# A change to a kernel

A Trainium2 kernel in raw Bass. Each change is traced through the code before it is run; then its result is given, and at the end why.

## The inputs

From the reference program:

~~~python
kernel_name = 'mk_gnn_preln_d2_gnn_r16_5bac3f'
~~~

The reference program's inputs, by name, type and shape:

~~~text
x: float32 [3125, 64]
src: int32 [103125]
dst: int32 [103125]
edge_attr_64: float32 [103125, 64]
node_vec1: float32 [3125, 1]
node_vec1_n2: float32 [3125, 1]
L0_gnn_W1l: float32 [64, 320]
L0_gnn_b1l: float32 [320]
L0_gnn_W1r: float32 [64, 320]
L0_gnn_b1r: float32 [320]
L0_gnn_att1: float32 [5, 64]
L0_gnn_bias1: float32 [64]
L0_gnn_W2l: float32 [64, 320]
L0_gnn_b2l: float32 [320]
L0_gnn_W2r: float32 [64, 320]
L0_gnn_b2r: float32 [320]
L0_gnn_att2: float32 [5, 64]
L0_gnn_bias2: float32 [64]
L0_gnn_Wfc: float32 [64, 64]
L0_gnn_bfc: float32 [64]
L1_gnn_ps_w: float32 [1, 64]
~~~

## The kernel

This version passes the check below. Parts that the changes do not touch are left out, as marked.

~~~python
from contextlib import ExitStack
import numpy as np
import concourse.bass as bass
from concourse import mybir
P = 128
N = 3125
E = 103125
F = 64
H = 5
HF = H * F
WN = 25
W = N // WN
# ... lines 13 to 18 stand in the diff
ROWP = ROW + 1
ZQ = [P, P, ZC - 2 * P]
# ... lines 21 to 23 left out
U = 4
S = 6
# ... lines 26 to 33 left out
KX = 3 * WN
KO = KX + 1
BIG = 1.0e30
# ... lines 37 to 42 left out
AX = mybir.AxisListType
# ... lines 44 to 52 left out
def shape_constants():
# ... lines 54 to 56 left out
    def put(name, value):
        c, w = at[name]
        a[:, c:c + w] = value
    head = np.arange(HW)[None, :] // WN
    node = np.arange(HW)[None, :] % WN
    put("ident", p == np.arange(P)[None, :])
    put("before", p < np.arange(P)[None, :])
# ... lines 64 to 73 stand in the diff
    return a
def build_program(nc, x, src, dst, edge_attr, node_vec1, node_vec1_n2,
# ... lines 76 to 81 left out
    def sb(name, shape, dt=F32):
        return ctx.enter_context(nc.sbuf_tensor(name, shape, dt))
    def sem(name):
        return ctx.enter_context(nc.semaphore(name))
    def dram(name, shape, dt=F32):
        return nc.dram_tensor(name, shape, dt).ap()
    with ctx:
        gat_rows = [dram(f"gat_rows{l}", [N, ROWP]) for l in range(2)]
        dst_rows = [dram(f"dst_rows{l}", [W + 1, KX, ZC], BF16) for l in range(2)]
# ... lines 91 to 98 left out
        def const(name, rows=P):
            c, w = at[name]
            return cst[0:rows, c:c + w]
# ... lines 102 to 107 stand in the diff
        att_mat = sb("att_mat", [P, 2, 3, HW])
        bias_tmp = sb("bias_tmp", [F + 1, HF])
        lin_tmp = sb("lin_tmp", [F + 1, HF])
        lin_sum = sb("lin_sum", [F + 1, H])
        bl_cols = sb("bl_cols", [F, 2, H])
        bias_col = sb("bias_col", [F, 2])
        out_bias = sb("out_bias", [F, 2])
# ... lines 115 to 117 left out
        early_b = sb("early_b", [P, S * U * ROWP])
# ... lines 119 to 146 left out
        xs = sb("xs", [CN, NC, F])
        xc_buf, xq_buf = sb("xc_buf", [P, NC * F]), sb("xq_buf", [P, NC * F])
        xc = xc_buf[0:CN, :].rearrange("p (c f) -> p c f", f=F)
        xq = xq_buf[0:CN, :].rearrange("p (c f) -> p c f", f=F)
        st = sb("st", [CN, 4, NC])
# ... lines 152 to 165 stand in the diff
        acc = acc_buf[0:HW, :].rearrange("p (w f) -> p w f", f=F + 1)
        acc2 = early_a[0:WN, :].rearrange("p (w f) -> p w f", f=F)
        resid = early_b[0:WN, 0:W * F].rearrange("p (w f) -> p w f", f=F)
# ... lines 169 to 185 left out
        scale = sb("scale", [HW, 2, U])
# ... lines 187 to 190 left out
        oh2 = sb("oh2", [P, U, WN])
        gate = sb("gate", [P, 2, U, WN])
        ps = ctx.enter_context(nc.psum_tensor("ps", [P, 8, 512], F32))
        loaded, phase = sem("loaded"), sem("phase")
        zeroed, weights_done = sem("zeroed"), sem("weights_done")
        counted, prefix_done, picked = sem("counted"), sem("prefix_done"), sem("picked")
        expanded, moved, expandedT, tab_ready, tab_stored = (
# ... lines 198 to 208 stand in the diff
                      "max_done1", "state_done0", "state_done1", "state_done2", "state_done3",
                      "nm_done0", "nm_done1", "p_half_done", "p_done", "scale_done", "p_turned", "p_e_done",
                      "sum_done", "acc_done0", "acc_done1", "acc_done2", "acc_done3"]
        es = {n: sem(n) for n in edge_names}
        gate_names = ["idx2_done", "prod_done", "pre_done", "pa_done", "oh2_done", "gate_done",
                      "sum2_done", "acc2_done0", "acc2_done1", "acc2_done2", "acc2_done3"]
        gs = {n: sem(n) for n in gate_names}
        gathered = [sem(f"gathered{u}") for u in range(S)]
        rel_loaded = [sem(f"rel_loaded{u}") for u in range(S)]
        dst_loaded = [sem(f"dst_loaded{u}") for u in range(S)]
        gathered2 = [sem(f"gathered2_{u}") for u in range(S)]
        ea_loaded = [sem(f"ea_loaded{u}") for u in range(S)]
        held_sp, held_pool, held_pe = sem("held_sp"), sem("held_pool"), sem("held_pe")
        final_done, feat_done, out_stored = sem("final_done"), sem("feat_done"), sem("out_stored")
        feat_stored, resid_loaded = sem("feat_stored"), sem("resid_loaded")
# ... lines 224 to 227 left out
        def hold(eng, semaphore, value):
            eng.wait_ge(semaphore, value)
            eng.sem_inc(held[eng], 1)
        def barrier(eng, n):
            eng.drain().then_inc(phase, 1)
            eng.wait_ge(phase, 5 * n)
        def logit_bank(u, hh):
            return (3, 4, 7)[(2 * u + hh) % 3]
        def window_regs(eng, engine_type, table, col, top):
            _, regs = nc.values_load_multi_w_load_instructions(
# ... lines 238 to 240 left out
        def edge_rounds(eng, layer, per_round, body):
            R = n_rounds(eng)
            with eng.Fori(0, R) as r:
                m_round = eng.snap((r + layer * R) * NIT + 1)
                per_round(r, eng.snap(m_round * S))
                def at_body(q):
                    m = eng.snap(m_round + q)
                    return q, eng.snap(m * S), m
                body(*at_body(0), True, False)
# ... lines 250 to 255 stand in the diff
            held[sp] = held_sp
            def load(dst_ap, src_ap):
                n_loads[0] += 16
                with nc.allow_non_contiguous_dma(reason="small weights and columns"):
                    sp.dma_start(dst_ap, src_ap).then_inc(loaded, 16)
# ... lines 261 to 290 left out
            for l in range(2):
                sp.dma_start(dst_rows[l][W], zero_rows[:, :]).then_inc(zero_stored, 16)
# ... lines 293 to 295 left out
            with sp.Fori(0, R) as r:
                hold(sp, tab_ready, r + 1)
                one = bass.ds(r, 1)
# ... lines 299 to 301 left out
                sp.dma_start(first_tab[one], first_o[:, :]).then_inc(tab_stored, 16)
                sp.dma_start(relT_tab[one].rearrange("a (g p) e -> (a p) g e", p=IP),
# ... lines 304 to 326 stand in the diff
                    ap = tab[one]
                    sp.dma_start(buf[:, :], ap.rearrange("a p i -> (a p) i") if len(ap.shape) == 3 else ap
                                 ).then_inc(tab_loaded[g], 16)
                hold(sp, tab_loaded[g], (r + 1) * (16 * len(bufs)))
            def edges(l):
                def per_round(r, k):
                    hold(sp, es["acc_done3"], k)
                    load_table(l, r, ((src_s, src_tab), (win_s, win_tab)))
                    cur[0] = r
                def body(q, k, m, is_first, is_last):
                    for u in range(S):
                        col = q * ITER + u * U
                        wins = window_regs(sp, mybir.EngineType.SP, win_s, col, W)
                        hold(sp, es["oh_done"], k + (u - S + 1))
                        sp.dma_start(rel_b[:, u, :],
                                     relT_tab[bass.ds(cur[0], 1), bass.ds(col, U), :].rearrange(
                                         "a i e -> (a i e)").partition_broadcast(KO)
                                     ).then_inc(rel_loaded[u], 16)
                        hold(sp, es["z_done2"], k + (u - S + 1))
                        for j in range(U):
                            sp.dma_start(dst_w[0:KX, u, j, :],
                                         dst_rows[l][bass.ds(wins[j], 1)].rearrange("a k z -> (a k) z")
                                         ).then_inc(dst_loaded[u], 16)
# ... lines 350 to 368 stand in the diff
            def body2(q, k, m, is_first, is_last):
                for u in range(S):
                    col = q * ITER + u * U
                    firsts = window_regs(sp, mybir.EngineType.SP, first_s, col, LAST)
                    hold(sp, gs["pre_done"], k + (u - S + 1))
                    for j in range(U):
                        sp.dma_start(ea[:, u, j, :], edge_attr[bass.ds(firsts[j], P), :]
# ... lines 376 to 378 left out
            sp.dma_start(out.rearrange("(w n) f -> n w f", n=WN), acc2[:, 0:W, :]).then_inc(out_stored, 16)
            sp.wait_ge(out_stored, 16)
        @block.gpsimd
        def _(pool):
            held[pool] = held_pool
            for s in list(es.values()) + list(gs.values()):
                pool.sem_inc(s, S)
            for ns in node_sem:
                for s in ns.values():
                    pool.sem_inc(s, 1)
            pool.wait_ge(counted, 2)
            barrier(pool, 1)
            def gathers(target, table, width, sems, done, used):
                def body(q, k, m, is_first, is_last):
                    for u in range(S):
                        pool.wait_ge(used, k + (u - S + 1))
                        hold(pool, done, k + (u + 1))
                        for j in range(U):
                            pool.indirect_dma_start(
                                out=target[:, u, j, :], out_offset=None, in_=table,
                                in_offset=bass.IndirectOffsetOnAxis(ap=idx[:, u, j:j + 1], axis=0)
# ... lines 400 to 411 stand in the diff
        def _(act):
            def root(n):
                act.wait_ge(var_done, n)
                act.activation(st[:, 2, :], st[:, 1, :], ACT.Sqrt).then_inc(sd_done, 1)
# ... lines 416 to 437 stand in the diff
                    act.copy(idx[:, u % S, :], src_s[:, bass.ds(table_col, U)]).then_inc(es["idx_done"], 1)
                def per_round(r, k):
                    act.wait_ge(tab_loaded[l], (r + 1) * 32)
                    for u in range(AHEAD):
                        make_idx(k, u, u * U)
                def exps(k, u, hh):
                    b = u % 2
                    act.wait_ge(es[f"nm_done{hh}"], k + (u + 1))
                    act.wait_ge(es["p_turned"], k + (u - 1))
                    for j in (2 * hh, 2 * hh + 1):
                        i = act.activation(p_T[:, b, j, :], ps[0:HW, logit_bank(u, hh), (j % 2) * P:(j % 2 + 1) * P], ACT.Exp,
                                           bias=nm[:, b, j:j + 1])
                    if hh == 0:
                        i.then_inc(es["p_half_done"], 1)
                    else:
                        i.then_inc(es["p_done"], 1)
                        act.wait_ge(es["acc_done3"], k + (u - 1))
                        act.activation(scale[:, b, :], dm[:, b, :], ACT.Exp).then_inc(es["scale_done"], 1)
                def copy_p(k, u):
                    act.wait_ge(es["p_turned"], k + (u + 1))
                    act.wait_ge(es["sum_done"], k + u)
                    act.copy(p_e[:, :, :].rearrange("p j k -> p (j k)"), ps[:, 5, 0:U * HW]
                             ).then_inc(es["p_e_done"], 1)
                def body(q, k, m, is_first, is_last):
                    for u in range(S + 2 if is_last else S):
                        b = u % 2
                        if u < S:
                            act.wait_ge(es["logit_done1"], k + (u - 1))
                            for z in range(2):
                                act.wait_ge(es[f"z_done{z}"], k + (u + 1))
                                act.activation(relu[:, b, z, :], ps[:, z, :], ACT.Relu
                                               ).then_inc(es[f"relu_done{z}"], 1)
                        if not (is_first and u < 2):
                            exps(k, u - 2, 1)
                            copy_p(k, u - 2)
                        if not (is_first and u < 1) and u <= S:
                            exps(k, u - 1, 0)
# ... lines 475 to 505 stand in the diff
            def per_round2(r, k):
# ... lines 507 to 509 left out
            def body2(q, k, m, is_first, is_last):
# ... lines 511 to 518 left out
        def _(pe):
            held[pe] = held_pe
            mm = pe.matmul
            ident = const("ident")
            def turn(o, i, rows_, start=True, stop=True):
                return mm(o, i, cst[0:rows_, at["ident"][0]:at["ident"][0] + rows_], start=start, stop=stop,
                          is_transpose=True)
# ... lines 526 to 528 left out
            mm(ps[:, 1, 0:1], const("ones"), cum[:, TC - 1:TC], start=True, stop=True).then_inc(prefix_done, 1)
            pe.wait_ge(counted, 2)
            R = n_rounds(pe)
            with pe.Fori(0, R) as r:
                for t in range(TC):
                    pe.wait_ge(picked, r * TC + (t + 1))
                    for a, lhs in enumerate((src_f[:, t, :], dst_f[:, t, 0:P], win_base[:, t, :],
                                             cst[:, at["tile_col"][0] + t:at["tile_col"][0] + t + 1])):
                        for hh in range(2):
                            m = mm(ps[0:P if a < 3 else 1, 2 * a + hh, 0:HALF], lhs,
# ... lines 539 to 541 left out
                for g in range(IG):
                    for t in range(TC):
                        m = mm(ps[0:IP, g // 3, (g % 3) * (P + 1):(g % 3 + 1) * (P + 1)],
# ... lines 545 to 577 stand in the diff
                    pe.wait_ge(dst_loaded[u], m_ * (16 * U))
# ... lines 579 to 616 left out
                def body(q, k, m, is_first, is_last):
                    for u in range(S + 2 if is_last else S):
                        lag1 = not (is_first and u < 1) and u <= S
                        lag2 = not (is_first and u < 2)
                        if u < S:
                            z_step(k, m, u)
                        if lag1:
                            logits(k, u - 1, 0)
                        if lag2:
                            turn_p(k, u - 2)
                        if lag1:
                            logits(k, u - 1, 1)
# ... lines 629 to 663 stand in the diff
                    pe.wait_ge(gathered2[u], m * (16 * U))
                    pe.wait_ge(gs["gate_done"], k + (u + 1))
                    pe.wait_ge(gs["acc2_done3"], k + (u - 1))
                    for j in range(U):
                        i = mm(ps[0:WN, b, j * F:(j + 1) * F], gate[:, b, j, :], feat_g[:, u, j, :],
# ... lines 669 to 672 left out
        def _(dve):
            TT, TS, STT, CP = dve.tensor_tensor, dve.tensor_scalar, dve.scalar_tensor_tensor, dve.tensor_copy
            def settle():
                dve.drain()
            dve.memset(src_i[:, TC - 1, :], 0)
            dve.memset(dst_i[:, TC - 1, :], -1)
# ... lines 679 to 686 stand in the diff
            dve.wait_ge(loaded, n_loads[0])
            CP(dst_f[:, :, 0:P], dst_i[:, :, :])
            CP(src_f[:, :, :], src_i[:, :, :])
            settle()
            TS(dst_y[:, :, :], dst_f[:, :, 0:P], 0.0, 1.0e6, ALU.is_lt, ALU.mult)
            dve.tensor_reduce(ext[:, 1, :], dst_f[:, :, 0:P], AX.X, ALU.max)
# ... lines 693 to 793 left out
            for l in range(2):
                TT(att_mat[:, l, 2, :], att_mat[:, l, 2, :], const("linsel"), ALU.add)
                STT(out_bias[:, l:l + 1], out_bias[:, l:l + 1], 1.0 / H, bias_col[:, l:l + 1], ALU.mult, ALU.add)
                for w_ext in (wl_ext, wr_ext):
                    TT(lin_tmp[:, :], w_ext[:, l, 0:HF], att_row[0:F + 1, l, :], ALU.mult)
                    settle()
                    dve.tensor_reduce(lin_sum[:, :], lin_tmp[:, :].rearrange("p (h f) -> p h f", h=H), AX.X, ALU.add)
                    settle()
# ... lines 802 to 810 stand in the diff
                TS(st[:, 0, :], st[:, 0, :], 1.0 / F, None, ALU.mult)
                settle()
                TT(xc[:, :, :], xs[:, :, :], st[:, 0, :].unsqueeze(2).to_broadcast([CN, NC, F]), ALU.subtract)
                settle()
                TT(xq[:, :, :], xc[:, :, :], xc[:, :, :], ALU.mult)
                settle()
                dve.tensor_reduce(st[:, 0, :], xq[:, :, :], AX.X, ALU.add)
                settle()
                TS(st[:, 1, :], st[:, 0, :], 1.0 / F, EPS, ALU.mult, ALU.add).then_inc(var_done, 1)
# ... lines 820 to 860 stand in the diff
                    dve.wait_ge(es["logit_done1"], k + (u - 2))
                    TS(oh[:, u % 3, :], rel_b[:, u % S, :], const("slot", KO), None, ALU.is_equal
                       ).then_inc(es["oh_done"], 1)
                def relu_last(k, u):
# ... lines 865 to 867 left out
                    TS(relu[0:n, u % 2, 2, :], ps[0:n, 2, :], 0.0, None, ALU.max).then_inc(es["relu_done2"], 1)
                def maxima(k, u, hh, wins):
# ... lines 870 to 877 left out
                    for j in (2 * hh, 2 * hh + 1):
# ... lines 879 to 885 left out
                        TT(state, m, state, ALU.min).then_inc(es[f"state_done{j}"], 1)
                def take_sums(k, u, wins):
                    dve.wait_ge(es["sum_done"], k + (u + 1))
                    dve.wait_ge(es["scale_done"], k + (u + 1))
                    for j in range(U):
                        a = acc[:, bass.ds(wins[j], 1), :].rearrange("p a f -> p (a f)")
                        dve.wait_ge(es[f"acc_done{(j - 1) % U}"], k + (u if j == 0 else u + 1))
                        STT(a, a, scale[:, u % 2, j:j + 1], ps[0:HW, 6, j * (F + 1):(j + 1) * (F + 1)],
                            ALU.mult, ALU.add).then_inc(es[f"acc_done{j}"], 1)
                def per_round(r, k):
                    dve.wait_ge(tab_loaded[l], (r + 1) * 32)
                def body(q, k, m, is_first, is_last):
                    col = q * ITER
                    if is_first:
                        one_hot(k, m, 0)
                        one_hot(k, m, 1)
                    wins = {}
                    for u in range(S + 2 if is_last else S):
                        lag1 = not (is_first and u < 1) and u <= S
                        lag2 = not (is_first and u < 2)
                        for v in (u - 2, u - 1):
                            if v not in wins and (not is_first or v >= 0) and v < S:
                                wins[v] = window_regs(dve, mybir.EngineType.DVE, win_s, col + v * U, W)
                        if u < S:
                            relu_last(k, u)
                        if lag1:
                            maxima(k, u - 1, 0, wins[u - 1])
                            maxima(k, u - 1, 1, wins[u - 1])
                        if lag2:
                            take_sums(k, u - 2, wins[u - 2])
                        if not (is_last and u + 2 >= S):
# ... lines 917 to 946 stand in the diff
            TT(xq[:, :, :], xc[:, :, :], st[:, 3, :].unsqueeze(2).to_broadcast([CN, NC, F]), ALU.mult)
            settle()
            TS(xq[:, :, :], xq[:, :, :], 0.0, None, ALU.max)
# ... lines 950 to 956 stand in the diff
                e = ea[:, u % S, :, :]
                TT(e, e, ps_row[:, :].unsqueeze(1).to_broadcast([P, U, F]), ALU.mult).then_inc(gs["prod_done"], 1)
                dve.wait_ge(gs["prod_done"], k + (u + 1))
                dve.tensor_reduce(pre[:, u % 2, :], e, AX.X, ALU.add).then_inc(gs["pre_done"], 1)
            def gates(k, u, col):
                TT(oh2[:, :, :], rel_s[:, bass.ds(col, U)].unsqueeze(2).to_broadcast([P, U, WN]),
# ... lines 963 to 967 left out
                TT(gate[:, u % 2, :, :], oh2[:, :, :], pa[:, u % 2, :].unsqueeze(2).to_broadcast([P, U, WN]),
                   ALU.mult).then_inc(gs["gate_done"], 1)
            def take_sums2(k, u, col):
                wins = window_regs(dve, mybir.EngineType.DVE, win_s, col, W)
                dve.wait_ge(gs["sum2_done"], k + (u + 1))
                for j in range(U):
                    a = acc2[:, bass.ds(wins[j], 1), :].rearrange("p a f -> p (a f)")
                    dve.wait_ge(gs[f"acc2_done{(j - 1) % U}"], k + (u if j == 0 else u + 1))
                    TT(a, a, ps[0:WN, u % 2, j * F:(j + 1) * F], ALU.add).then_inc(gs[f"acc2_done{j}"], 1)
# ... lines 977 to 994 left out
            TT(acc2[:, 0:W, :], acc2[:, 0:W, :], resid[:, :, :], ALU.add).then_inc(final_done, 1)
# ... lines 996 to 1012 left out
~~~

## The check

Each version is built for the chip and then run in the instruction-level simulator with its race detector on. The run must end, and the outputs must be finite and agree with the reference within bounds. A version can fail by a data race, a semaphore race, a deadlock, NaN or inf, wrong values, a read of memory that it has not written, or a refusal by the build. The simulator fills memory that was never written with NaN and refuses most reads of bytes that still belong to an earlier tile.

## Change 1, to the kernel above

~~~diff
--- before.py
+++ after.py
@@ -13,6 +13,7 @@
 HW = H * WN
 CN = 5 * WN
 NC = N // CN
+UC = 5
 LIN = 2 * H
 ZC = HF + LIN
 ROW = ZC + F + 1
@@ -64,10 +65,10 @@
     put("ones", 1.0)
     put("headmask", np.concatenate([(q * P + p) // F == head for q in range(3)], axis=1))
     put("linsel", 1.0 * (p - F == head) - 1.0 * (p - F - H == head))
-    put("outside", np.where((p < WN) & (p != node) | (p == KX), -BIG, 0.0))
+    put("outside", np.where((p % 3 == 0) & (p < KX) & (p // 3 != node) | (p == KX), -BIG, 0.0))
     put("nodesel", (p % WN == np.arange(WN)[None, :]) & (p < CN))
     put("winsel", p // WN == np.arange(5)[None, :])
-    put("slot", np.where(p < KX, p % WN, np.where(p == KX, WN, -7)))
+    put("slot", np.where(p <= KX, p // 3, -7))
     put("item_col", p + IP * np.arange(IG)[None, :])
     put("tile_col", p + P * np.arange(TC)[None, :])
     put("item_row", np.arange(ITEMS)[None, :])
@@ -102,6 +103,7 @@
         outside = sb("outside", [P, HW], BF16)
         wl_ext = sb("wl_ext", [F + 1, 2, ROW])
         wr_ext = sb("wr_ext", [F + 1, 2, ZC])
+        wlr_ext = sb("wlr_ext", [F + 1, 2, ZC])
         wfc_ext = sb("wfc_ext", [F + 1, F])
         att_row = sb("att_row", [P, 2, HF])
         att_col = sb("att_col", [P, 2, 3])
@@ -152,14 +154,15 @@
         cj = sb("cj", [CN, NC])
         ci = sb("ci", [WN, W])
         h_node = sb("h_node", [CN, F])
-        h_T = sb("h_T", [F + 1, CN])
-        row_o = sb("row_o", [CN, ROWP])
-        parts = sb("parts", [CN, 3, ZC], BF16)
+        h_T = sb("h_T", [F + 1, UC, CN])
+        row_o = early_b[0:CN, 0:UC * ROWP].rearrange("p (u k) -> p u k", u=UC)
+        parts = early_b[0:CN, UC * ROWP:UC * ROWP + UC * 3 * ZC // 2].bitcast(BF16).rearrange(
+            "p (u s z) -> p u s z", u=UC, s=3)
         rest = sb("rest", [CN, ZC])
         z_loop = sb("z_loop", [CN, HF])
-        s_loop = sb("s_loop", [CN, 3, H])
+        s_loop = sb("s_loop", [CN, 2, H])
         d_loop = sb("d_loop", [CN, H, WN])
-        inv_l = sb("inv_l", [HW, 5])
+        inv_l = sb("inv_l", [HW, UC, 5])
         mean_x = sb("mean_x", [HW, 5, F])
         mean_T = sb("mean_T", [F, 5, HW])
         neg_max = sb("neg_max", [HW, W + 1])
@@ -198,11 +201,13 @@
             sem("expanded"), sem("moved"), sem("expandedT"), sem("tab_ready"), sem("tab_stored"))
         var_done, sd_done = sem("var_done"), sem("sd_done")
         zero_stored = sem("zero_stored")
-        node_names = ["h_node_done", "h_turned", "h_T_done", "proj_done", "row_done", "parts_done",
-                      "loop_spread", "loop_turned", "loop_done", "stored",
-                      "mean_done", "mean_turned", "mean_T_done", "mixed", "fc_done", "resid_done"]
-        node_sem = [{n: sem(f"{n}{g}") for n in node_names} for g in range(3)]
-        node_dma = [sem(f"node_dma{l}") for l in range(2)]
+        project_names = ["h_T_done", "proj_done", "row_done", "hi_done", "rest_done", "mid_done",
+                         "parts_done", "loop_spread", "loop_turned", "loop_done"]
+        mean_names = ["mean_done", "mean_turned", "mean_T_done", "mixed"]
+        node_names = [["h_node_done", "h_turned"] + project_names, mean_names + project_names,
+                      mean_names + ["h_T_done", "fc_done", "resid_done"]]
+        node_sem = [{n: sem(f"{n}{g}") for n in node_names[g]} for g in range(3)]
+        node_dma = [[sem(f"node_dma{l}_{u}") for u in range(UC)] for l in range(2)]
         acc_init, tab_loaded = sem("acc_init"), [sem(f"tab_loaded{g}") for g in range(3)]
         edge_names = ["idx_done", "oh_done", "z_done0", "z_done1", "z_done2", "relu_done0",
                       "relu_done1", "relu_done2", "logit_done0", "logit_done1", "max_done0",
@@ -250,6 +255,11 @@
                 with eng.Fori(1, NIT - 1) as q:
                     body(*at_body(q), False, False)
                 body(*at_body(NIT - 1), False, True)
+        def chunk_bodies(eng, body):
+            body(0, 0, True, False)
+            with eng.Fori(1, NC // UC - 1) as i:
+                body(i, eng.snap(i * UC), False, False)
+            body(NC // UC - 1, NC - UC, False, True)
         block = ctx.enter_context(nc.Block())
         @block.sync
         def _(sp):
@@ -304,23 +314,30 @@
                              relT_o[:, :, :]).then_inc(tab_stored, 16)
                 hold(sp, tab_stored, (r + 1) * 80)
             barrier(sp, 1)
-            def store_projections(l, c):
+            def store_projections(l):
                 ns = node_sem[l]
-                hold(sp, ns["row_done"], c + 2)
-                sp.dma_start(gat_rows[l][bass.ds(c * CN, CN), :], row_o[:, :]).then_inc(node_dma[l], 16)
-                hold(sp, ns["parts_done"], c + 2)
-                for v in range(5):
-                    sp.dma_start(
-                        dst_rows[l][bass.ds(c * 5 + v, 1)].rearrange("a (s n) z -> (a n) s z", n=WN),
-                        parts[v * WN:(v + 1) * WN, :, :]).then_inc(node_dma[l], 16)
-                hold(sp, node_dma[l], (c + 1) * 96)
-                sp.sem_inc(ns["stored"], 1)
-            def start_state(l):
-                for h in range(H):
-                    sp.dma_start(acc[h * WN:(h + 1) * WN, 0:W, :],
-                                 gat_rows[l].rearrange("(w n) k -> n w k", n=WN)[:, :, ZC:ROW]
-                                 ).then_inc(acc_init, 16)
-                sp.wait_ge(acc_init, 16 * H * (l + 1))
+                def start_state(i, c, u):
+                    hold(sp, node_dma[l][u], (i + 1) * 32)
+                    src_ap = gat_rows[l][bass.ds((c + u) * CN, CN), ZC:ROW].rearrange("(w n) k -> n w k", n=WN)
+                    for h in range(H):
+                        sp.dma_start(acc[h * WN:(h + 1) * WN, bass.ds((c + u) * 5, 5), :], src_ap
+                                     ).then_inc(acc_init, 16)
+                def body(i, c, is_first, is_last):
+                    for u in range(UC):
+                        rows_at = bass.ds((c + u) * CN, CN)
+                        hold(sp, ns["row_done"], c + (u + 2))
+                        sp.dma_start(gat_rows[l][rows_at, :], row_o[:, u, :]).then_inc(node_dma[l][u], 16)
+                        hold(sp, ns["parts_done"], c + (u + 2))
+                        sp.dma_start(dst_rows[l].rearrange("w (n s) z -> (w n) s z", s=3)[rows_at],
+                                     parts[:, u, :, :]).then_inc(node_dma[l][u], 16)
+                        if u >= 1:
+                            start_state(i, c, u - 1)
+                        elif not is_first:
+                            start_state(i - 1, c - UC, UC - 1)
+                    if is_last:
+                        start_state(i, c, UC - 1)
+                chunk_bodies(sp, body)
+                sp.wait_ge(acc_init, 16 * H * NC * (l + 1))
             def load_table(g, r, bufs):
                 one = bass.ds(r, 1)
                 for buf, tab in bufs:
@@ -350,19 +367,16 @@
                 cur = [0]
                 edge_rounds(sp, l, per_round, body)
             for l in range(2):
-                with sp.Fori(0, NC) as c:
-                    store_projections(l, c)
-                barrier(sp, 2 + 3 * l)
-                start_state(l)
-                barrier(sp, 3 + 3 * l)
+                store_projections(l)
+                barrier(sp, 2 + 2 * l)
                 edges(l)
-                barrier(sp, 4 + 3 * l)
+                barrier(sp, 3 + 2 * l)
             sp.wait_ge(feat_done, 1)
             sp.dma_start(feat_rows.rearrange("(c p) f -> p c f", p=CN), xq[:, :, :]).then_inc(feat_stored, 16)
             sp.dma_start(resid_rows.rearrange("(c p) f -> p c f", p=CN), xs[:, :, :]).then_inc(feat_stored, 16)
             sp.wait_ge(feat_stored, 32)
             sp.dma_start(resid[:, :, :], resid_rows.rearrange("(w n) f -> n w f", n=WN)).then_inc(resid_loaded, 16)
-            barrier(sp, 8)
+            barrier(sp, 6)
             def per_round2(r, k):
                 hold(sp, gs["acc2_done3"], k)
                 load_table(2, r, ((src_s, src_tab), (rel_s, rel_tab), (win_s, win_tab), (first_s, first_tab)))
@@ -400,12 +414,11 @@
                             ).then_inc(sems[u], 16)
                 return body
             for l in range(2):
-                barrier(pool, 2 + 3 * l)
-                barrier(pool, 3 + 3 * l)
+                barrier(pool, 2 + 2 * l)
                 edge_rounds(pool, l, lambda r, k: None,
                             gathers(rows, gat_rows[l][:, :], ROWP, gathered, es["idx_done"], es["sum_done"]))
-                barrier(pool, 4 + 3 * l)
-            barrier(pool, 8)
+                barrier(pool, 3 + 2 * l)
+            barrier(pool, 6)
             edge_rounds(pool, 0, lambda r, k: None,
                         gathers(feat_g, feat_rows[:, :], F, gathered2, gs["idx2_done"], gs["sum2_done"]))
         @block.scalar
@@ -416,22 +429,43 @@
             act.wait_ge(counted, 2)
             barrier(act, 1)
             root(1)
-            def project(l, c):
-                ns = node_sem[l]
-                act.wait_ge(ns["proj_done"], c + 2)
-                act.wait_ge(ns["stored"], c + 1)
-                act.wait_ge(ns["loop_done"], c + 1)
-                act.activation(row_o[:, 0:ROW], ps[0:CN, 0, 0:ROW], ACT.Copy).then_inc(ns["row_done"], 1)
-            def turn_mean(ns, c):
-                act.wait_ge(ns["mean_turned"], c + 2)
-                act.wait_ge(ns["mixed"], c + 1)
-                act.activation(mean_T[:, 0:4, :].rearrange("p v k -> p (v k)"), ps[0:F, 4, 0:4 * HW], ACT.Copy)
-                act.activation(mean_T[:, 4, :], ps[0:F, 5, 0:HW], ACT.Copy).then_inc(ns["mean_T_done"], 1)
-            def mix(ns, l, c, used):
-                act.wait_ge(ns["mixed"], c + 2)
-                act.wait_ge(used, c + 1)
-                act.activation(h_T[0:F, :], ps[0:F, 6, 0:CN], ACT.Relu, bias=out_bias[:, l:l + 1],
-                               scale=1.0 / H).then_inc(ns["h_T_done"], 1)
+            def node_stage(g):
+                ns = node_sem[g]
+                def turn_h(c, u):
+                    act.wait_ge(ns["h_turned"], c + (u + 2))
+                    act.activation(h_T[0:F, u % UC, :], ps[0:F, 6, 0:CN], ACT.Copy).then_inc(ns["h_T_done"], 1)
+                def turn_mean(c, u):
+                    act.wait_ge(ns["mean_turned"], c + (u + 2))
+                    act.wait_ge(ns["mixed"], c + (u + 1))
+                    act.activation(mean_T[:, 0:4, :].rearrange("p v k -> p (v k)"), ps[0:F, 4, 0:4 * HW], ACT.Copy)
+                    act.activation(mean_T[:, 4, :], ps[0:F, 5, 0:HW], ACT.Copy).then_inc(ns["mean_T_done"], 1)
+                def finish_layer(c, u):
+                    act.wait_ge(ns["mixed"], c + (u + 2))
+                    act.activation(h_T[0:F, u % UC, :], ps[0:F, 6, 0:CN], ACT.Relu, bias=out_bias[:, g - 1:g],
+                                   scale=1.0 / H).then_inc(ns["h_T_done"], 1)
+                def projections(i, c, u):
+                    if not (isinstance(i, int) and i == 0):
+                        act.wait_ge(node_dma[g][u], i * 32)
+                    act.wait_ge(ns["proj_done"], c + (u + 2))
+                    act.activation(parts[:, u, 0, :], ps[0:CN, 1, 0:ZC], ACT.Copy).then_inc(ns["hi_done"], 1)
+                    act.activation(row_o[:, u, 0:ROW], ps[0:CN, 0, 0:ROW], ACT.Copy).then_inc(ns["row_done"], 1)
+                    act.wait_ge(ns["rest_done"], c + (u + 2))
+                    act.activation(parts[:, u, 1, :], rest[:, :], ACT.Copy).then_inc(ns["mid_done"], 1)
+                def body(i, c, is_first, is_last):
+                    for u in range(UC):
+                        more = not (is_last and u == UC - 1)
+                        if g > 0 and more:
+                            turn_mean(c, u + 1)
+                        if g < 2:
+                            projections(i, c, u)
+                        if more:
+                            (finish_layer if g > 0 else turn_h)(c, u + 1)
+                if g > 0:
+                    turn_mean(0, 0)
+                    finish_layer(0, 0)
+                else:
+                    turn_h(0, 0)
+                chunk_bodies(act, body)
             def edges(l):
                 def make_idx(k, u, table_col):
                     act.wait_ge(es["sum_done"], k + (u - S + 1))
@@ -475,31 +509,14 @@
                         if not (is_last and u + AHEAD >= S):
                             make_idx(k, u + AHEAD, q * ITER + (u + AHEAD) * U)
                 edge_rounds(act, l, per_round, body)
-            ns = node_sem[0]
-            with act.Fori(0, NC) as c:
-                act.wait_ge(ns["h_turned"], c + 2)
-                act.wait_ge(ns["proj_done"], c + 1)
-                act.activation(h_T[0:F, :], ps[0:F, 2, 0:CN], ACT.Copy).then_inc(ns["h_T_done"], 1)
-                project(0, c)
-            barrier(act, 2)
-            barrier(act, 3)
-            edges(0)
-            barrier(act, 4)
-            ns = node_sem[1]
-            with act.Fori(0, NC) as c:
-                turn_mean(ns, c)
-                mix(ns, 0, c, ns["proj_done"])
-                project(1, c)
-            barrier(act, 5)
+            for l in range(2):
+                node_stage(l)
+                barrier(act, 2 + 2 * l)
+                edges(l)
+                barrier(act, 3 + 2 * l)
+            node_stage(2)
+            root(2)
             barrier(act, 6)
-            edges(1)
-            barrier(act, 7)
-            ns = node_sem[2]
-            with act.Fori(0, NC) as c:
-                turn_mean(ns, c)
-                mix(ns, 1, c, ns["fc_done"])
-            root(2)
-            barrier(act, 8)
             def make_idx2(k, u, table_col):
                 act.wait_ge(gs["sum2_done"], k + (u - S + 1))
                 act.copy(idx[:, u % S, :], src_s[:, bass.ds(table_col, U)]).then_inc(gs["idx2_done"], 1)
@@ -545,33 +562,64 @@
                                pick[:, t, g * IP:(g + 1) * IP], dst_f[:, t, :], start=(t == 0), stop=(t == TC - 1))
                 m.then_inc(expandedT, 1)
             barrier(pe, 1)
-            def project(l, c):
-                ns = node_sem[l]
-                pe.wait_ge(ns["h_T_done"], c + 2)
-                pe.wait_ge(ns["row_done"], c + 1)
-                pe.wait_ge(ns["loop_spread"], c + 1)
-                mm(ps[0:CN, 0, 0:ROW], h_T[:, :], wl_ext[:, l, :], start=True, stop=True)
-                mm(ps[0:CN, 1, 0:ZC], h_T[:, :], wr_ext[:, l, :], start=True, stop=True
-                   ).then_inc(ns["proj_done"], 1)
-            def spread_loops(l, c):
-                ns = node_sem[l]
-                pe.wait_ge(ns["loop_spread"], c + 2)
-                pe.wait_ge(ns["loop_done"], c + 1)
-                mm(ps[0:HW, 3, 0:5], d_loop[:, :, :].rearrange("p h n -> p (h n)"), const("winsel", CN),
-                   start=True, stop=True).then_inc(ns["loop_turned"], 1)
-            def turn_mean(ns, c):
-                pe.wait_ge(ns["mean_done"], c + 2)
-                hold(pe, ns["mean_T_done"], c + 1)
-                for v in range(5):
-                    m = turn(ps[0:F, 4 + v // 4, (v % 4) * HW:(v % 4 + 1) * HW], mean_x[:, v, :], HW)
-                m.then_inc(ns["mean_turned"], 1)
-            def mix(ns, l, c):
-                pe.wait_ge(ns["mean_T_done"], c + 2)
-                hold(pe, ns["h_T_done"], c + 1)
-                for h in range(H):
-                    m = mm(ps[0:F, 6, 0:CN], wl_ext[0:F, l, h * F:(h + 1) * F],
-                           mean_T[:, :, h * WN:(h + 1) * WN], start=(h == 0), stop=(h == H - 1))
-                m.then_inc(ns["mixed"], 1)
+            def node_stage(g):
+                ns = node_sem[g]
+                def turn_h(c, u):
+                    pe.wait_ge(ns["h_node_done"], c + (u + 2))
+                    hold(pe, ns["h_T_done"], c + (u + 1))
+                    turn(ps[0:F, 6, 0:CN], h_node[:, :], CN).then_inc(ns["h_turned"], 1)
+                def turn_mean(c, u):
+                    pe.wait_ge(ns["mean_done"], c + (u + 2))
+                    hold(pe, ns["mean_T_done"], c + (u + 1))
+                    for v in range(5):
+                        m = turn(ps[0:F, 4 + v // 4, (v % 4) * HW:(v % 4 + 1) * HW], mean_x[:, v, :], HW)
+                    m.then_inc(ns["mean_turned"], 1)
+                def mix(c, u):
+                    pe.wait_ge(ns["mean_T_done"], c + (u + 2))
+                    hold(pe, ns["h_T_done"], c + (u + 1))
+                    for h in range(H):
+                        m = mm(ps[0:F, 6, 0:CN], wl_ext[0:F, g - 1, h * F:(h + 1) * F],
+                               mean_T[:, :, h * WN:(h + 1) * WN], start=(h == 0), stop=(h == H - 1))
+                    m.then_inc(ns["mixed"], 1)
+                def project(c, u):
+                    pe.wait_ge(ns["h_T_done"], c + (u + 2))
+                    pe.wait_ge(ns["row_done"], c + (u + 1))
+                    pe.wait_ge(ns["loop_spread"], c + (u + 1))
+                    mm(ps[0:CN, 1, 0:ZC], h_T[:, u, :], wr_ext[:, g, :], start=True, stop=True)
+                    mm(ps[0:CN, 0, 0:ROW], h_T[:, u, :], wl_ext[:, g, :], start=True, stop=True)
+                    mm(ps[0:CN, 2, 0:ZC], h_T[:, u, :], wlr_ext[:, g, :], start=True, stop=True
+                       ).then_inc(ns["proj_done"], 1)
+                def spread_loops(c, u):
+                    pe.wait_ge(ns["loop_spread"], c + (u + 2))
+                    pe.wait_ge(ns["loop_done"], c + (u + 1))
+                    mm(ps[0:HW, 3, 0:5], d_loop[:, :, :].rearrange("p h n -> p (h n)"), const("winsel", CN),
+                       start=True, stop=True).then_inc(ns["loop_turned"], 1)
+                def final_linear(c, u):
+                    pe.wait_ge(ns["h_T_done"], c + (u + 2))
+                    pe.wait_ge(ns["resid_done"], c + (u + 1))
+                    mm(ps[0:CN, 7, 0:F], h_T[:, u, :], wfc_ext[:, :], start=True, stop=True
+                       ).then_inc(ns["fc_done"], 1)
+                def body(i, c, is_first, is_last):
+                    for u in range(UC):
+                        more = not (is_last and u == UC - 1)
+                        if more:
+                            (turn_mean if g > 0 else turn_h)(c, u + 1)
+                        if g == 2:
+                            final_linear(c, u)
+                        else:
+                            project(c, u)
+                            if not (is_first and u == 0):
+                                spread_loops(c, u - 1)
+                        if g > 0 and more:
+                            mix(c, u + 1)
+                    if g < 2 and is_last:
+                        spread_loops(c, UC - 1)
+                if g > 0:
+                    turn_mean(0, 0)
+                    mix(0, 0)
+                else:
+                    turn_h(0, 0)
+                chunk_bodies(pe, body)
             def edges(l):
                 def z_step(k, m_, u):
                     pe.wait_ge(gathered[u], m_ * (16 * U))
@@ -629,35 +677,13 @@
                         if lag2:
                             sums(k, u - 2)
                 edge_rounds(pe, l, lambda r, k: None, body)
-            ns = node_sem[0]
-            with pe.Fori(0, NC) as c:
-                pe.wait_ge(ns["h_node_done"], c + 2)
-                hold(pe, ns["h_T_done"], c + 1)
-                turn(ps[0:F, 2, 0:CN], h_node[:, :], CN).then_inc(ns["h_turned"], 1)
-                project(0, c)
-                spread_loops(0, c)
-            barrier(pe, 2)
-            barrier(pe, 3)
-            edges(0)
-            barrier(pe, 4)
-            ns = node_sem[1]
-            with pe.Fori(0, NC) as c:
-                turn_mean(ns, c)
-                mix(ns, 0, c)
-                project(1, c)
-                spread_loops(1, c)
-            barrier(pe, 5)
+            for l in range(2):
+                node_stage(l)
+                barrier(pe, 2 + 2 * l)
+                edges(l)
+                barrier(pe, 3 + 2 * l)
+            node_stage(2)
             barrier(pe, 6)
-            edges(1)
-            barrier(pe, 7)
-            ns = node_sem[2]
-            with pe.Fori(0, NC) as c:
-                turn_mean(ns, c)
-                mix(ns, 1, c)
-                pe.wait_ge(ns["h_T_done"], c + 2)
-                pe.wait_ge(ns["resid_done"], c + 1)
-                mm(ps[0:CN, 7, 0:F], h_T[:, :], wfc_ext[:, :], start=True, stop=True).then_inc(ns["fc_done"], 1)
-            barrier(pe, 8)
             def body2(q, k, m, is_first, is_last):
                 for u in range(S):
                     b = u % 2
@@ -679,8 +705,7 @@
             dve.memset(zero_rows[:, :], 0.0)
             dve.memset(wl_ext[:, :, :], 0.0)
             dve.memset(att_col[:, :, :], 0.0)
-            dve.memset(h_T[:, :], 1.0)
-            dve.memset(row_o[:, :], 0.0)
+            dve.memset(h_T[:, :, :], 1.0)
             dve.memset(neg_max[:, :], 0.0)
             settle()
             dve.memset(cum[:, :], 1.0).then_inc(zeroed, 1)
@@ -802,9 +827,12 @@
                     TS(w_ext[:, l, HF:HF + H], lin_sum[:, :], 0.2, None, ALU.mult)
                     TS(w_ext[:, l, HF + H:ZC], lin_sum[:, :], -0.2, None, ALU.mult)
                     settle()
+            TT(wlr_ext[:, :, :], wl_ext[:, :, 0:ZC], wr_ext[:, :, :], ALU.add)
             barrier(dve, 1)
+            dve.memset(early_b[0:CN, 0:UC * ROWP], 0.0)
             dve.memset(dst_w[:, :, :, :], 0.0)
             dve.memset(acc[:, :, :], 1.0)
+            settle()
             def center(n):
                 dve.tensor_reduce(st[:, 0, :], xs[:, :, :], AX.X, ALU.add)
                 settle()
@@ -820,41 +848,59 @@
                 dve.wait_ge(sd_done, n)
                 dve.reciprocal(st[:, 3, :], st[:, 2, :])
                 settle()
-            def project(l, c):
-                ns = node_sem[l]
-                r_ps = ps[0:CN, 1, :]
-                dve.wait_ge(ns["proj_done"], c + 2)
-                dve.wait_ge(ns["stored"], c + 1)
-                CP(parts[:, 0, :], r_ps[:, 0:ZC])
-                settle()
-                TT(rest[:, :], r_ps[:, 0:ZC], parts[:, 0, :], ALU.subtract)
-                settle()
-                CP(parts[:, 1, :], rest[:, :])
-                settle()
-                TT(parts[:, 2, :], rest[:, :], parts[:, 1, :], ALU.subtract).then_inc(ns["parts_done"], 1)
-                dve.wait_ge(ns["row_done"], c + 2)
-                TT(z_loop[:, :], row_o[:, 0:HF], r_ps[:, 0:HF], ALU.add)
-                TT(s_loop[:, 0, :], row_o[:, HF:HF + H], r_ps[:, HF:HF + H], ALU.add)
-                settle()
-                STT(z_loop[:, :], z_loop[:, :], 0.0, att_row[0:CN, l, :], ALU.max, ALU.mult)
-                settle()
-                dve.tensor_reduce(s_loop[:, 1, :], z_loop[:, :].rearrange("p (h f) -> p h f", h=H), AX.X, ALU.add)
-                settle()
-                STT(s_loop[:, 2, :], s_loop[:, 1, :], 0.8, s_loop[:, 0, :], ALU.mult, ALU.add)
-                settle()
-                dve.wait_ge(ns["loop_turned"], c + 1)
-                TT(d_loop[:, :, :], s_loop[:, 2, :].unsqueeze(2).to_broadcast([CN, H, WN]),
-                   const("nodesel", CN).unsqueeze(1).to_broadcast([CN, H, WN]), ALU.mult
-                   ).then_inc(ns["loop_spread"], 1)
-                dve.wait_ge(ns["loop_turned"], c + 2)
-                TS(neg_max[:, bass.ds(c * 5, 5)], ps[0:HW, 3, 0:5], -1.0, None, ALU.mult
-                   ).then_inc(ns["loop_done"], 1)
-            def mean(ns, c):
-                dve.reciprocal(inv_l[:, :], acc[:, bass.ds(c * 5, 5), F])
-                settle()
-                dve.wait_ge(ns["mean_turned"], c + 1)
-                TT(mean_x[:, :, :], acc[:, bass.ds(c * 5, 5), 0:F],
-                   inv_l[:, :].unsqueeze(2).to_broadcast([HW, 5, F]), ALU.mult).then_inc(ns["mean_done"], 1)
+            def node_stage(g):
+                ns = node_sem[g]
+                def h_of(c, u):
+                    dve.wait_ge(ns["h_turned"], c + (u + 1))
+                    TS(h_node[:, :], xc[:, bass.ds(c + u, 1), :].rearrange("p a f -> p (a f)"),
+                       st[:, 3, bass.ds(c + u, 1)], 0.0, ALU.mult, ALU.max).then_inc(ns["h_node_done"], 1)
+                def mean(c, u):
+                    a = acc[:, bass.ds((c + u) * 5, 5), :]
+                    dve.reciprocal(inv_l[:, u % UC, :], a[:, :, F])
+                    settle()
+                    dve.wait_ge(ns["mean_turned"], c + (u + 1))
+                    TT(mean_x[:, :, :], a[:, :, 0:F],
+                       inv_l[:, u % UC, :].unsqueeze(2).to_broadcast([HW, 5, F]), ALU.mult).then_inc(ns["mean_done"], 1)
+                def take_loops(c, u):
+                    dve.wait_ge(ns["loop_turned"], c + (u + 2))
+                    TS(neg_max[:, bass.ds((c + u) * 5, 5)], ps[0:HW, 3, 0:5], -1.0, None, ALU.mult
+                       ).then_inc(ns["loop_done"], 1)
+                def project(c, u, lag):
+                    dve.wait_ge(ns["proj_done"], c + (u + 2))
+                    z_ps = ps[0:CN, 2, :]
+                    STT(z_loop[:, :], z_ps[:, 0:HF], 0.0, att_row[0:CN, g, :], ALU.max, ALU.mult)
+                    dve.wait_ge(ns["hi_done"], c + (u + 2))
+                    TT(rest[:, :], ps[0:CN, 1, 0:ZC], parts[:, u, 0, :], ALU.subtract).then_inc(ns["rest_done"], 1)
+                    settle()
+                    dve.tensor_reduce(s_loop[:, 0, :], z_loop[:, :].rearrange("p (h f) -> p h f", h=H), AX.X, ALU.add)
+                    if lag:
+                        take_loops(c, u - 1)
+                    settle()
+                    STT(s_loop[:, 1, :], s_loop[:, 0, :], 0.8, z_ps[:, HF:HF + H], ALU.mult, ALU.add)
+                    dve.wait_ge(ns["mid_done"], c + (u + 2))
+                    TT(parts[:, u, 2, :], rest[:, :], parts[:, u, 1, :], ALU.subtract).then_inc(ns["parts_done"], 1)
+                    settle()
+                    dve.wait_ge(ns["loop_turned"], c + (u + 1))
+                    TT(d_loop[:, :, :], s_loop[:, 1, :].unsqueeze(2).to_broadcast([CN, H, WN]),
+                       const("nodesel", CN).unsqueeze(1).to_broadcast([CN, H, WN]), ALU.mult
+                       ).then_inc(ns["loop_spread"], 1)
+                def add_linear(c, u):
+                    dve.wait_ge(ns["fc_done"], c + (u + 2))
+                    xr = xs[:, bass.ds(c + u, 1), :].rearrange("p a f -> p (a f)")
+                    TT(xr, xr, ps[0:CN, 7, 0:F], ALU.add).then_inc(ns["resid_done"], 1)
+                def body(i, c, is_first, is_last):
+                    for u in range(UC):
+                        if not (is_last and u + 2 >= UC):
+                            (mean if g > 0 else h_of)(c, u + 2)
+                        if g == 2:
+                            add_linear(c, u)
+                        else:
+                            project(c, u, not (is_first and u == 0))
+                    if g < 2 and is_last:
+                        take_loops(c, UC - 1)
+                for u in range(2):
+                    (mean if g > 0 else h_of)(0, u)
+                chunk_bodies(dve, body)
             def edges(l):
                 def one_hot(k, m, u):
                     dve.wait_ge(rel_loaded[u % S], (m + u // S) * 16)
@@ -917,30 +963,12 @@
                             one_hot(k, m, u + 2)
                 edge_rounds(dve, l, per_round, body)
             center(1)
-            ns = node_sem[0]
-            with dve.Fori(0, NC) as c:
-                dve.wait_ge(ns["h_turned"], c + 1)
-                TS(h_node[:, :], xc[:, bass.ds(c, 1), :].rearrange("p a f -> p (a f)"),
-                   st[:, 3, bass.ds(c, 1)], 0.0, ALU.mult, ALU.max).then_inc(ns["h_node_done"], 1)
-                project(0, c)
-            barrier(dve, 2)
-            barrier(dve, 3)
-            edges(0)
-            barrier(dve, 4)
-            ns = node_sem[1]
-            with dve.Fori(0, NC) as c:
-                mean(ns, c)
-                project(1, c)
-            barrier(dve, 5)
-            barrier(dve, 6)
-            edges(1)
-            barrier(dve, 7)
-            ns = node_sem[2]
-            with dve.Fori(0, NC) as c:
-                mean(ns, c)
-                dve.wait_ge(ns["fc_done"], c + 2)
-                xr = xs[:, bass.ds(c, 1), :].rearrange("p a f -> p (a f)")
-                TT(xr, xr, ps[0:CN, 7, 0:F], ALU.add).then_inc(ns["resid_done"], 1)
+            for l in range(2):
+                node_stage(l)
+                barrier(dve, 2 + 2 * l)
+                edges(l)
+                barrier(dve, 3 + 2 * l)
+            node_stage(2)
             dve.memset(acc2[:, :, :], 0.0)
             settle()
             center(2)
@@ -950,7 +978,7 @@
             settle()
             TT(xq[:, :, :], xq[:, :, :], cj[:, :].unsqueeze(2).to_broadcast([CN, NC, F]), ALU.mult
                ).then_inc(feat_done, 1)
-            barrier(dve, 8)
+            barrier(dve, 6)
             def product(k, m, u):
                 dve.wait_ge(ea_loaded[u % S], (m + u // S) * (16 * U))
                 dve.wait_ge(gs["pa_done"], k + (u - 1))
~~~

### Trace

1. Hunks in order.
 - UC = 5 is added. "outside" and "slot" are re-indexed from `p % WN` to `p // 3`.
 - `wlr_ext` is new.
 - `h_T` becomes [65,5,125]. `row_o` and `parts` become views of `early_b`. `s_loop` loses a row and `inv_l` gains a slot dim.
 - Node semaphores become per-stage lists, and `node_dma` becomes [2][5].
 - `chunk_bodies` is added.
 - SP: chunked stores, `start_state` per chunk on `acc_init`, barriers renumbered 2..6.
 - Pool: barriers only.
 - ACT, PE, DVE: `node_stage(g)` software-pipelined over banks 0-7.
 - DVE prologue: `row_o` memset moved after barrier 1 as `early_b`, plus `wlr_ext` sum and a `settle()`.

2. Sizes. ZC=330, ROW=395, ROWP=396. `row_o` takes 5*396=1980 words and `parts` 5*3*330/2=2475 words, ending at 4455 of 24*396=9504. The bitcast gives 4950 bf16 = 5*3*330. The two views do not overlap. Net growth per partition is about 2000+2640+80-1584-1980-20 = 1136 bytes, small; the full total cannot be formed.

3. Does the new dst layout agree everywhere printed? The store uses "w (n s) z -> (w n) s z", so table row k = 3n+s. Rows ds((c+u)*125,125) cover five windows, partition v*25+n, as the nodes of the chunk. "slot" gives k//3 = n for k<75, and 75//3 = 25 = WN for KX, the old value. "outside" needs one row per node: `p % 3 == 0` picks s=0. `dst_w[0:KX]` loads k in order. Row W is beyond (w n)=3125 and keeps its zeros. Consistent.

4. `wlr_ext` = `wl_ext[:, :, 0:ZC]` + `wr_ext`, after the loop's last `settle()` and before `barrier(dve, 1)`. h·wlr equals the old row_o + r_ps sums, bias row included, so z_loop and the linear part keep their values up to rounding.

5. Loop counts. `chunk_bodies`: c=0; i=1..3 with c=5,10,15; then c=20. DVE prelude makes chunks 0,1; first body makes 2..6; a middle one c+2..c+6; the last stops at u=2, chunk 24. PE and ACT prelude chunk 0, bodies n+1, ending at 24. Semaphores start at 1 (`pool.sem_inc(s, 1)`), so c+(u+2) means chunk c+u finished. Every name used in stage g is in `node_names[g]`.

6. Stage 0, trip n. PE: turn_h(n+1) needs h_node_done of n+1 and h_T_done of n. Then project(n), which needs row_done and loop_spread of n-1. Then spread_loops(n-1). DVE: h_of(n+2) needs h_turned of n+1, which PE issues before project(n). DVE project(n) calls take_loops(n-1), needing PE spread_loops(n-1), which asks only for loop_spread of n-1 and loop_done of n-2. Does any of this need DVE's d_loop(n)? No: `pe.wait_ge(ns["loop_spread"], c + (u + 2))` with u-1 asks for n-1. For n=0 lag is False and loop_turned>=1 is met by the start value. At the end both tails run for 24. No cycle.

7. Stage 1. PE order: turn_mean(n+1), project(n), spread(n-1), mix(n+1). ACT: turn_mean(n+1), projections(n), finish(n+1). DVE: mean(n+2), project(n). ACT turn_mean(n+1) needs PE's first item and mixed of n, issued in the previous trip. PE turn_mean(n+1) needs mean_done of n+1 (DVE trip n-1, or the prelude) and mean_T_done of n (ACT trip n-1). ACT projections(n) needs rest_done(n); DVE gets there after mean(n+2), which needs only mean_turned of n+1. Trip 0 starts with mean(1) waiting mean_turned>=2, met by PE's prelude. Closed.

8. PSUM banks. Bank 1: ACT hi reads it, DVE `rest` reads after `hi_done`, and PE rewrites after loop_spread. Bank 0: ACT only, freed by row_done. Bank 2: DVE only; its last read, the s_loop STT, is followed by `settle()` before the TT that raises loop_spread. Bank 3: loop_done guards PE. Banks 4,5: mean_T_done. Bank 6: h_T_done hold. Bank 7: resid_done. While DVE reads bank 1, ACT is on bank 0. No two engines share a bank unordered.

9. SBUF within DVE. z_loop write, settle, reduce; s_loop[0], settle, STT; s_loop[1], settle, TT d_loop. `rest` is written, settled, then read with parts[1] after `mid_done`; the next `rest` write follows that wait and a settle. d_loop is rewritten only after loop_turned of n-1. All closed.

10. `parts` and `row_o` slot reuse. ACT waits `node_dma[g][u]` >= i*32, which is both stores of rounds 0..i-1; round i's stores cannot start, since they need this ACT's row_done. DVE's write of parts[u,2] follows hi_done, so inherits that wait. The Trainium skill's DMA page warns that two DMAs in flight on one semaphore can satisfy an intermediate wait; here the waits are for the full 32 of each pair, and SP's start_state waits before the next pair on that semaphore. Closed.

11. h_T slot reuse in stage 2, where the old `used` wait is gone. finish(n+1) overwrites the slot read by final_linear(n-4). It waits for mix(n+1), issued by PE after final_linear(n), which waited resid_done of n-1; DVE had waited fc_done of n-1. A semaphore chain covers it. In stage 1, ACT waited proj_done.

12. `acc` is now overwritten during the node stage. In stage 0, could DVE's memset of 1.0 still be running? The new `settle()` precedes h_of, and row_done descends from it. In stage 1, mean reads chunk n; start_state(n) needs its row store, hence proj_done, h_T_done, mixed, mean_done(n). Reads ahead by mean(n+2) touch other columns. start_state(i-1, c-5, 4) at c=5 takes chunk 4 and waits 32: correct. Source [25,5,65] matches destination. Total 25*5*16=2000 per layer equals `16 * H * NC * (l + 1)`.

13. `early_b` against the gather. Before edges, SP has held on every node_dma, the last through the is_last tail, then barrier 2. After edges, barrier 3 precedes ACT's writes. Is pad column 395 ever NaN? The memset over 1980 words writes it for layer 0; in layer 1 those columns coincide with gathered rows' pad column, zero. The memset reaches ACT through h_node_done. Hidden views of `early_b` cannot be listed, but the whole of it is the size of the gather target.

14. Barriers: each engine now runs 1, 2, 3, 4, 5, 6; Pool and SP likewise. The removed middle barrier protected acc loading, now covered by the acc_init wait before barrier 2/4. neg_max is written and read by DVE.

15. Operands: matmul widths 395, 330, 330, 5 fit a bank; each DVE instruction has one PSUM tensor; ACT writes bf16 into SBUF, not PSUM. `parts` starts at byte 7920, aligned.

16. Weighing. No step ended in a fault. The riskiest new access is SP's chunked write of `acc` while DVE's mean runs, closed by `hold(sp, node_dma[l][u], (i + 1) * 32)` behind the row_done chain and by the added settle. What remains is unseen aliasing and space. The forecast is that the version passes.

Verdict before the run: it passes the check (chance of passing: 87 in 100).

### Result

The version passed the check.

## Why change 1 passed

A near version failed with a data race:

~~~text
RaceCondition: Single-core race (core 0)
WRITE(inv_l) without proper synchronization with prior op READ(inv_l) which is DVE instruction #5013, but this WRITE is only synchronized with DVE instructions through #5012.
Prior Instruction I-12112 : DVE TensorTensor wait:S[mean_turned1]>=1 out=[dt.float32@mean_x_set:[[320, 125], [1, 320]]] in=[dt.float32@acc_buf_set:[[8190, 125], [65, 5], [1, 64]], dt.float32@inv_l_set:[[5, 125], [1, 5], [0, 64]]] op=AluOpType.mult  update:S[mean_done1]++1
Current Instruction I-12113 : DVE Reciprocal out=[dt.float32@inv_l_set:[[5, 125], [1, 5]]] in=[dt.float32@acc_buf_set+389:[[8190, 125], [65, 5]]] 
~~~

From that version to this one:

~~~diff
--- before.py
+++ after.py
@@ -163,5 +163,5 @@
         s_loop = sb("s_loop", [CN, 2, H])
         d_loop = sb("d_loop", [CN, H, WN])
-        inv_l = sb("inv_l", [HW, 5])
+        inv_l = sb("inv_l", [HW, UC, 5])
         mean_x = sb("mean_x", [HW, 5, F])
         mean_T = sb("mean_T", [F, 5, HW])
@@ -857,9 +857,9 @@
                 def mean(c, u):
                     a = acc[:, bass.ds((c + u) * 5, 5), :]
-                    dve.reciprocal(inv_l[:, :], a[:, :, F])
+                    dve.reciprocal(inv_l[:, u % UC, :], a[:, :, F])
                     settle()
                     dve.wait_ge(ns["mean_turned"], c + (u + 1))
                     TT(mean_x[:, :, :], a[:, :, 0:F],
-                       inv_l[:, :].unsqueeze(2).to_broadcast([HW, 5, F]), ALU.mult).then_inc(ns["mean_done"], 1)
+                       inv_l[:, u % UC, :].unsqueeze(2).to_broadcast([HW, 5, F]), ALU.mult).then_inc(ns["mean_done"], 1)
                 def take_loops(c, u):
                     dve.wait_ge(ns["loop_turned"], c + (u + 2))
~~~

The weak place is reuse of `inv_l`. The new DVE prelude runs `mean(0, 0)` and `mean(0, 1)` back to back. The `TT` that reads `inv_l` is followed at once by the next reciprocal, and the `settle()` in `mean` comes only after that reciprocal.

In the near version both calls used the same five words. The message names exactly this pair. I-12112 reads `inv_l` and updates `mean_done1`. I-12113 writes it, reading `acc_buf` at offset 389 = 5*65 + 64, the divisor column of chunk 1. The write was synchronized only through #5012, while the reader was #5013.

`inv_l[:, u % UC, :]` puts the two calls in slots 0 and 1. The bodies pass u = 2 to 6, giving slots 2, 3, 4, 0, 1, so a slot returns after five chunks. By then the drains in the intervening `mean` calls cover its reader. Stage 2 needs this too, because `add_linear` has no drain and its `fc_done` wait for chunk n does not cover the read in `mean(n+2)`.

The old kernel had one slot. There `project` drained between means in stage 1, and the `fc_done` wait for the same chunk covered the read in stage 2. The deciding rule, that on VectorE an overwrite by an instruction that does not itself read those bytes needs a drain or a covering wait after the earlier read, comes from the message.

On a chip. No chip run of this version is shown, and a pass in the simulator leaves that open.

The trace in hindsight. The forecast was right, but the deciding place was never traced. `inv_l` appears only as "a slot dim" in step 1 and inside the byte sum of step 2; step 9, on SBUF within DVE, covers `z_loop`, `s_loop`, `rest` and `d_loop` but not `inv_l`.

Step 7 is false in "Trip 0 starts with mean(1) waiting mean_turned>=2": that call is in the DVE prelude, and the first body starts with `mean(0, 2)`, waiting for 3, which PE's `turn_mean(0, 1)` supplies. Its finding of no deadlock stands.

Step 13's account of the gather target and pad column rests on left-out lines. The pass settles, for the simulator, the doubts on space and hidden views of `early_b`.

To carry over. When a loop is software-pipelined so that one helper runs twice in a row on VectorE, check each scratch tile in it for a write that follows the previous call's read with no drain or covering wait, the prelude included.
